# A change to a kernel

A Trainium2 kernel in raw Bass. Each change is traced through the code before it is run; then its result is given, and at the end why.

## The inputs

From the reference program:

~~~python
kernel_name = 'mk_adaln_attn_ffn_d1_seqx_r8_685fd6'
~~~

The reference program's inputs, by name, type and shape:

~~~text
x: float32 [128, 32, 256]
cond_2048: float32 [128, 256]
L0_cond_W_ih: float32 [256, 768]
L0_cond_W_hh: float32 [256, 768]
L0_cond_b_ih: float32 [768]
L0_cond_b_hh: float32 [768]
L0_attn_Wq: float32 [256, 256]
L0_attn_bq: float32 [256]
L0_attn_Wk: float32 [256, 256]
L0_attn_bk: float32 [256]
L0_attn_Wv: float32 [256, 256]
L0_attn_bv: float32 [256]
L0_attn_Wo: float32 [256, 256]
L0_attn_bo: float32 [256]
L0_cond2_coupling: float32 [256, 256]
L0_cond2_bias: float32 [256]
L0_ffn_w_gate: float32 [832, 256]
L0_ffn_w_up: float32 [832, 256]
L0_ffn_w_down: float32 [256, 832]
~~~

## The kernel

This version passes the check below. Parts that the changes do not touch are left out, as marked.

~~~python
from contextlib import ExitStack
import concourse.bass as bass
from concourse import mybir
F32 = mybir.dt.float32
BF16 = mybir.dt.bfloat16
ALU = mybir.AluOpType
ACT = mybir.ActivationFunctionType
X = mybir.AxisListType.X
T = 32
B = 128
NI = 832
NK = 7
DT = 0.01
EPSILON = 0.08
ALPHA = 0.7
BETA = 0.8
CLAMP = 20.0
MAGIC = 12582912.0
TINY = 1e-5
class Engine:
    def __init__(self, name, sem):
        self.name, self.sem, self.count, self.todo, self.seen = name, sem, 0, [], {}
    def __call__(self, make, *waits, inc=True):
        need = []
        for w in waits:
            if w is not None and self.seen.get(id(w[0]), 0) < w[1]:
                self.seen[id(w[0])] = w[1]
# ... lines 28 to 32 left out
    def run(self, eng):
        for make, need, inc in self.todo:
            for sem, value in need:
                eng.wait_ge(sem, value)
            ins = make(eng)
            if inc:
                ins.then_inc(self.sem, 1)
def build(nc, xT, condT, wih, whh, bih, bhh, wq, wk, wv, wo, bqkvo, coupT, cbias, wgT, wuT, wdT, out):
# ... lines 41 to 43 left out
    A = K1 * BETA
    SH = ALPHA / BETA
    with ExitStack() as ctx:
        def sb(name, shape, dt=F32):
            return ctx.enter_context(nc.sbuf_tensor(name, shape, dt))
        def sem(name):
            return ctx.enter_context(nc.semaphore(name))
        PS = ctx.enter_context(nc.psum_tensor("PS", [128, 8, 512], F32))
        x_s = sb("x_s", [128, 2, T * B])
        h_s = sb("h_s", [128, 2, T * B])
        q_s = sb("q_s", [128, 2, T * B])
        k_s = sb("k_s", [128, 2, T * B])
        x1n = k_s[:, :, :].rearrange("p c n -> p (c n)").rearrange("p (t d) -> p t d", d=256)
        cond = sb("cond", [128, 2, B])
        wrk = sb("wrk", [128, 4864])
        coup = sb("coup", [128, 2, 256])
        wo_s = sb("wo_s", [128, 2, 256])
        wqkv = sb("wqkv", [128, 3, 2, 256])
        bi = sb("bi", [128, 6])
        bh = sb("bh", [128, 6])
        bg = sb("bg", [128, 6])
        ba = sb("ba", [128, 4, 2])
        cb = sb("cb", [128, 2])
        ident = sb("ident", [128, 128])
        identb = sb("identb", [128, 128], BF16)
        ones = sb("ones", [128, 128])
        wg_q = sb("wg_q", [128, 2, NI], BF16)
        wu_q = sb("wu_q", [128, 2, NI], BF16)
        wd_q = sb("wd_q", [128, NK, 256], BF16)
        wsum = sb("wsum", [128, 4])
        wmean = sb("wmean", [128, 4])
        wscale = sb("wscale", [128, 4])
        big = sb("big", [128, 9216])
        s_pe, s_act, s_dve, s_pool = sem("s_pe"), sem("s_act"), sem("s_dve"), sem("s_pool")
        PE, AC, DV, PO = (Engine("tensor", s_pe), Engine("scalar", s_act),
                          Engine("vector", s_dve), Engine("gpsimd", s_pool))
        SP = Engine("sync", None)
        dma_sems = []
        def load(dst, src, *waits):
            s = sem(f"ld{len(dma_sems)}")
            dma_sems.append(s)
            SP(lambda e: e.dma_start(dst, src).then_inc(s, 16), *waits, inc=False)
            return (s, 16)
        kp = lambda d: d.rearrange("(k p) n -> p k n", p=128)
        xv = xT.rearrange("(k p) t b -> p k t b", p=128)
        whh_s = wrk[:, 0:1536].rearrange("p (k n) -> p k n", k=2)
        wih_s = wrk[:, 1536:3072].rearrange("p (k n) -> p k n", k=2)
        l_wih = load(wih_s, kp(wih))
        l_x = []
        def load_x(n):
            dst = x_s[:, :, n * 512:(n + 1) * 512].rearrange("p k (t b) -> p k t b", b=B)
            l_x.append([load(dst[:, k], xv[:, k, 4 * n:4 * n + 4, :]) for k in range(2)])
        load_x(0)
        l_bi, l_bh = load(bi[:, :], bih), load(bh[:, :], bhh)
        l_whh = load(whh_s, kp(whh))
        l_cond = load(cond[:, :, :], kp(condT))
        l_ba = load(ba[:, :, :], bqkvo)
        l_wqkv = [load(wqkv[:, i], kp(w)) for i, w in enumerate((wq, wk, wv))]
        load_x(1)
        wstage = wrk[:, 3072:3072 + 2 * NI]
        l_wg = load(wstage.rearrange("p (k n) -> p k n", k=2), kp(wgT))
        for n in range(2, 8):
            load_x(n)
        l_wo = load(wo_s[:, :, :], kp(wo))
        l_coup = load(coup[:, :, :], kp(coupT))
        l_cb = load(cb[:, :], cbias)
        t_o = PO(lambda e: e.memset(ones[:, :], 1.0))
        t_i = PO(lambda e: e.memset(ident[:, :], 0.0))
        t_id = PO(lambda e: e.affine_select(out=ident[:, :], in_=ident[:, :], compare_op=ALU.not_equal, fill=1.0,
                                            base=0, pattern=[[-1, 128]], channel_multiplier=1), t_i)
        t_idb = PO(lambda e: e.tensor_copy(identb[:, :], ident[:, :]), t_id)
        t_bg = DV(lambda e: e.tensor_tensor(bg[:, 0:4], bi[:, 0:4], bh[:, 0:4], ALU.add), l_bi, l_bh)
        t_bg = DV(lambda e: e.tensor_copy(bg[:, 4:6], bi[:, 4:6]), l_bi)
        def quantise(i, src, dst, loaded, size):
            t = DV(lambda e: e.tensor_reduce(wsum[:, i:i + 1], src, X, ALU.add, apply_absolute_value=True), loaded)
            t = PE(lambda e: e.matmul(PS[:, 7, i:i + 1], ones[:, :], wsum[:, i:i + 1], start=True, stop=True), t, t_o)
            t = DV(lambda e: e.tensor_scalar(wmean[:, i:i + 1], PS[:, 7, i:i + 1], 1.0 / size, TINY,
                                             ALU.mult, ALU.max), t)
            t = DV(lambda e: e.reciprocal(wscale[:, i:i + 1], wmean[:, i:i + 1]), t)
            t2 = DV(lambda e: e.tensor_scalar(dst, src, wscale[:, i:i + 1], 0.5, ALU.mult, ALU.is_gt), t)
            t1 = DV(lambda e: e.tensor_scalar(src, src, wscale[:, i:i + 1], -0.5, ALU.mult, ALU.is_lt), t2)
            return DV(lambda e: e.tensor_tensor(dst, dst, src, ALU.subtract), t1)
        gi = big[:, 0:6144].rearrange("p (r m n) -> p r m n", r=2, m=6)
        g_ar, g_r, g_u, g_v, g_n, g_az, g_z, g_o, g_zh, g_a, g_h0, g_h1 = (
            big[:, 6144 + 256 * i:6144 + 256 * (i + 1)] for i in range(12))
        bulk_free = [None] * 4
        bulk_n = [0]
        def bulk(weight, moving, evacuate, *waits):
            slot = bulk_n[0] % 4
            bulk_n[0] += 1
            bank = 3 + slot
            for k in range(2):
                t = PE(lambda e, k=k: e.matmul(PS[:, bank, :], weight(k), moving(k), start=k == 0, stop=k == 1),
                       bulk_free[slot], *waits, inc=k == 1)
            def later():
                bulk_free[slot] = evacuate(PS[:, bank, :], t)
                return bulk_free[slot]
            return later
        t_gi = {}
        gi_read = [None, None]
        def gi_unit(n, m):
            later = bulk(lambda k: wih_s[:, k, m * 128:(m + 1) * 128], lambda k: x_s[:, k, n * 512:(n + 1) * 512],
                           lambda p, t: AC(lambda e: e.activation(gi[:, n % 2, m, :], p, ACT.Identity,
                                                                  bias=bg[:, m:m + 1]), t, t_bg, gi_read[n % 2]),
                           l_wih, *l_x[n])
            def evac():
                t_gi[n] = later()
            return evac
        t_h = {}
        def qk_unit(n, i):
            w, m = divmod(i, 2)
            dst = (q_s, k_s)[w][:, m, :].rearrange("p (b t) -> p b t", t=T)[:, :, 4 * n:4 * n + 4]
            return bulk(lambda k: wqkv[:, w, k, m * 128:(m + 1) * 128], lambda k: hb[:, k, :, 4 * n:4 * n + 4],
                        lambda p, t: AC(lambda e: e.activation(dst, p.rearrange("p (b t) -> p b t", t=4),
                                                               ACT.Identity, bias=ba[:, w, m:m + 1]), t, l_ba),
                        l_wqkv[w], t_h[4 * n + 3])
        for m in range(6):
            gi_unit(0, m)()
        hprev = lambda k: cond[:, k, :]
        hfull = cond[:, :, :]
        tk_prev = t_wz = None
        hb = h_s[:, :, :].rearrange("p k (b t) -> p k b t", t=T)
        t_hp = l_cond
        t_ar = t_az = t_u = None
        PR, PN, PZ = PS[:, 0, 0:256], PS[:, 1, 0:256], PS[:, 2, 0:256]
        two = lambda a: a.rearrange("p (m n) -> p m n", m=2)
        t_oz = None
        fill = []
        t_qk = None
        for t in range(T):
            n, col = t // 4, (t % 4) * B
            gis = gi[:, n % 2, :, col:col + B]
            tk = {}
            for name, bank, m0, free in (("r", 0, 0, t_ar), ("n", 1, 4, t_u), ("z", 2, 2, t_az)):
                for m in range(2):
                    for k in range(2):
                        tk[name] = PE(lambda e, bank=bank, m=m, m0=m0, k=k, hp=hprev: e.matmul(
                            PS[:, bank, m * 128:(m + 1) * 128], whh_s[:, k, (m0 + m) * 128:(m0 + m + 1) * 128],
                            hp(k), start=k == 0, stop=k == 1), free, t_hp, l_whh, inc=(m, k) == (1, 1))
            if t % 4 == 0:
                fill = [(gi_unit, n + 1, m) for m in range(6)] if n < 7 else []
                if n > 0:
                    fill = [f for i in range(4) for f in fill[i * 3 // 2:(i + 1) * 3 // 2] + [(qk_unit, n - 1, i)]]
            share = -(-len(fill) // (4 - t % 4))
            evacs = [f(*a) for f, *a in fill[:share]]
            fill = fill[share:]
            t_ar = DV(lambda e, g=gis: e.tensor_tensor(two(g_ar), two(PR), g[:, 0:2], ALU.add), tk["r"], t_gi[n])
            t_r = AC(lambda e: e.activation(g_r, g_ar, ACT.Sigmoid), t_ar)
            for m in range(2):
                t_u = DV(lambda e, m=m: e.scalar_tensor_tensor(
                    g_u[:, m * 128:(m + 1) * 128], PN[:, m * 128:(m + 1) * 128], bh[:, 4 + m:5 + m],
                    g_r[:, m * 128:(m + 1) * 128], ALU.add, ALU.mult), t_r, tk["n"])
            t_v = DV(lambda e, g=gis: e.tensor_tensor(two(g_v), two(g_u), g[:, 4:6], ALU.add), t_u)
            t_n = AC(lambda e: e.activation(g_n, g_v, ACT.Tanh), t_v)
            t_az = DV(lambda e, g=gis: e.tensor_tensor(two(g_az), two(PZ), g[:, 2:4], ALU.add), tk["z"], t_oz)
            gi_read[n % 2] = t_az
            t_z = AC(lambda e: e.activation(g_z, g_az, ACT.Sigmoid), t_az)
            t_oz = AC(lambda e: e.activation(g_o, g_az, ACT.Sigmoid, scale=-1.0), t_az)
            t_zh = PO(lambda e, hf=hfull: e.tensor_tensor(two(g_zh), two(g_z), hf, ALU.mult), t_z, t_hp)
            t_a = DV(lambda e: e.tensor_tensor(g_a, g_n, g_o, ALU.mult), t_n, t_oz)
            hnew = two((g_h0, g_h1)[t % 2])
            t_hp = DV(lambda e, hn=hnew: e.tensor_tensor(hn, two(g_a), two(g_zh), ALU.add), t_a, t_zh,
                      t_h.get(t - 2), tk_prev)
            tk_prev = tk["z"]
            t_h[t] = PO(lambda e, hn=hnew, t=t: e.tensor_copy(hb[:, :, :, t], hn), t_hp)
            hprev = lambda k, hn=hnew: hn[:, k]
            hfull = hnew
            for f in evacs:
                t_qk = f() or t_qk
            if t == 4:
                t_wg = quantise(0, wstage, wg_q[:, :, :].rearrange("p k n -> p (k n)"),
                                l_wg, NI * 256)
                l_wu = load(wstage.rearrange("p (k n) -> p k n", k=2), kp(wuT), t_wg)
            if t == 8:
                t_wu = quantise(1, wstage, wu_q[:, :, :].rearrange("p k n -> p (k n)"),
                                l_wu, NI * 256)
            if t == 8:
                wdst = wrk[:, 3072:3072 + 1792]
                t_wz = DV(lambda e: e.memset(wrk[64:128, 3072 + 1536:3072 + 1792], 0.0), t_wu)
                wdv = wdst.rearrange("p (k n) -> p k n", k=NK)
                l_wd = [load(wdv[:, 0:6], wdT[0:768, :].rearrange("(k p) n -> p k n", p=128), t_wu),
                        load(wdv[0:64, 6], wdT[768:832, :], t_wu)]
            if t == 13:
                DV(lambda e: e.tensor_scalar(wsum[:, 3:4], wsum[:, 0:1], 1.0, None, ALU.mult), t_wz, l_wd[0], l_wd[1])
                t_wd = quantise(2, wdst, wd_q[:, :, :].rearrange("p k n -> p (k n)"), l_wd[0], NI * 256)
        for i in range(4):
            t_qk = qk_unit(7, i)()
        Vs = [big[:, 1024 * r:1024 * (r + 1)].rearrange("p (g n) -> p g n", g=4) for r in range(2)]
        PT = [big[:, 2048 + 2048 * r:4096 + 2048 * r].rearrange("p (u n) -> p u n", u=16) for r in range(2)]
        Sc, Sm, Ee, Pn = (big[:, 6144 + 512 * i:6656 + 512 * i].rearrange("p (u n) -> p u n", u=16)
                          for i in range(4))
        mx, sm, ri = (big[:, 8192 + 16 * i:8208 + 16 * i] for i in range(3))
        t_old = [t_hp, gi_read[0], gi_read[1], t_oz, t_h[T - 1]]
        t_zero = [PO(lambda e, r=r: e.memset(PT[r][:, :, :], 0.0), *t_old) for r in range(2)]
        banks = PS[:, 0:4, :].rearrange("p g n -> p (g n)").rearrange("p (u n) -> p u n", u=16)
        feats = PS[:, 5:7, :].rearrange("p g n -> p (g n)").rearrange("p (g k n) -> p g k n", g=4, k=2)
        bc = lambda v: v.rearrange("p (u o) -> p u o", o=1).broadcast_to([128, 16, 32])
        quads = [slice(32 * j, 32 * j + 32) for j in range(4)]
        a_S, a_V, a_Vp, a_sc, a_sm, a_e, a_p, a_PT, a_pv, a_F, a_o = ({} for _ in range(11))
        def unit(g, hd):
            return (hd % 2) * 8 + g * 2 + hd // 2
        def a_scores(i):
            for g in range(4):
                for hd in range(4):
                    a, kk, cc, u = 64 * (hd % 2), hd // 2, (4 * i + g) * 128, unit(g, hd)
                    a_S[i] = PE(lambda e, a=a, kk=kk, cc=cc, u=u: e.matmul(
                        PS[:, u // 4, u % 4 * 128:(u % 4 + 1) * 128], q_s[a:a + 64, kk, cc:cc + 128],
                        k_s[a:a + 64, kk, cc:cc + 128], start=True, stop=True),
                        t_qk, t_az, bulk_free[0], a_sc.get(i - 1), inc=hd == 3 and g == 3)
        def a_values(i, hf):
            for g in (2 * hf, 2 * hf + 1):
                for k in range(2):
                    r = PE(lambda e, k=k, g=g: e.matmul(
                        PS[:, 4, (g % 2) * 256:(g % 2) * 256 + 256], h_s[:, k, (4 * i + g) * 128:(4 * i + g + 1) * 128],
                        wqkv[:, 2, k, :], start=k == 0, stop=k == 1), a_V.get("free"), t_h[T - 1], bulk_free[1],
                        l_wqkv[2], inc=k == 1)
            a_Vp[i, hf] = r
        def a_keep_values(i, hf):
            a_V["free"] = a_V[i] = AC(lambda e: e.activation(
                Vs[i % 2][:, 2 * hf:2 * hf + 2, :].rearrange("p g n -> p (g n)"), PS[:, 4, :], ACT.Copy),
                a_Vp[i, hf], a_pv.get(i - 2), *t_old)
        def a_keep_scores(i):
            for r in quads:
                a_sc[i] = AC(lambda e, r=r: e.activation(Sc[r], banks[r, :, r], ACT.Copy, scale=0.5),
                             a_S[i], a_sm.get(i - 1), *t_old)
        def a_maximum(i):
            r = DV(lambda e: e.tensor_reduce(mx, Sc, X, ALU.max), a_sc[i], *t_old)
            a_sm[i] = DV(lambda e: e.tensor_tensor(Sm, Sc, bc(mx), ALU.subtract), r, a_e.get(i - 1))
        def a_exp(i):
            a_e[i] = AC(lambda e: e.activation(Ee, Sm, ACT.Exp), a_sm[i], a_p.get(i - 1))
        def a_normal(i):
            r = DV(lambda e: e.tensor_reduce(sm, Ee, X, ALU.add), a_e[i])
            r = DV(lambda e: e.reciprocal(ri, sm), r)
            a_p[i] = DV(lambda e: e.tensor_tensor(Pn, Ee, bc(ri), ALU.mult), r)
        def a_turn(i):
            for r in quads:
                a_PT[i] = DV(lambda e, r=r: e.transpose(PT[i % 2][r, :, r], Pn[r, :, :]), a_p[i], t_zero[i % 2],
                             a_pv.get(i - 2))
        def a_feats(i):
            for g in range(4):
                for hd in range(4):
                    a, off = 64 * (hd % 2), ((g % 2) * 2 + hd // 2) * 128
                    a_pv[i] = PE(lambda e, a=a, g=g, hd=hd, off=off: e.matmul(
                        PS[a:a + 64, 5 + g // 2, off:off + 128], Vs[i % 2][:, g, hd * 64:(hd + 1) * 64],
                        PT[i % 2][:, unit(g, hd), :], start=True, stop=True),
                        a_PT[i], a_V[i], a_F.get(i - 1), bulk_free[2], bulk_free[3], inc=hd == 3 and g == 3)
        def a_keep_feats(i):
            for kk in range(2):
                a_F[i] = AC(lambda e, kk=kk: e.activation(
                    q_s[:, kk, i * 512:(i + 1) * 512].rearrange("p (g n) -> p g n", g=4), feats[:, :, kk, :],
                    ACT.Identity, bias=ba[:, 2, kk:kk + 1]), a_pv[i], a_S[i])
        def a_project(i, m):
            for k in range(2):
                r = PE(lambda e, k=k: e.matmul(
                    PS[:, 7, :], wo_s[:, k, m * 128:(m + 1) * 128], q_s[:, k, i * 512:(i + 1) * 512],
                    start=k == 0, stop=k == 1), a_F[i], a_o.get("free"), l_wo, t_wd, inc=k == 1)
            a_o[i, m] = r
        def a_add(i, m):
            xd = x_s[:, m, :].rearrange("p (t b) -> p t b", b=B)[:, :, 16 * i:16 * i + 16]
            a_o["free"] = DV(lambda e: e.scalar_tensor_tensor(
                xd, PS[:, 7, :].rearrange("p (b t) -> p t b", t=T), ba[:, 3, m:m + 1], xd,
                ALU.add, ALU.add), a_o[i, m])
        for i in range(10):
            now, one, two_ = i < 8, 0 <= i - 1 < 8, 0 <= i - 2 < 8
            if now:
                a_scores(i)
# ... lines 310 to 312 left out
            if now:
                a_keep_scores(i)
                a_keep_values(i, 0)
                a_values(i, 1)
                a_maximum(i)
                a_exp(i)
                a_keep_values(i, 1)
            if two_:
                a_add(i - 2, 0)
                a_project(i - 2, 1)
# ... lines 323 to 328 left out
            if one:
                a_feats(i - 1)
                a_keep_feats(i - 1)
        t_x1 = a_o["free"]
        t_cb = DV(lambda e: e.tensor_scalar(cb[:, :], cb[:, :], SH, None, ALU.subtract), l_cb)
        x1_bank, x1_done, t_dd = {}, {}, {}
        def x1_turn(n):
            bank = 2 + n % 4
            for j in range(4):
                r = PE(lambda e, j=j: e.transpose(
                    PS[:, bank, j * 128:(j + 1) * 128], x_s[:, j % 2, (2 * n + j // 2) * B:(2 * n + j // 2 + 1) * B],
                    ident[:, :]), t_x1, x1_bank.get(n % 4), t_id, a_sc[7], a_V[7], a_F[7], inc=j == 3)
            x1_done[n] = r
        def x1_keep(n):
            bank = 2 + n % 4
            dst = x1n[:, 2 * n:2 * n + 2, :].rearrange("p t d -> p (t d)")
            x1_bank[n % 4] = AC(lambda e: e.activation(dst, PS[:, bank, :], ACT.Copy), x1_done[n], a_S[7])
        def drive(n):
            for k in range(2):
                t_dd[n] = AC(lambda e, k=k: e.activation(
                    x_s[:, k, n * 512:(n + 1) * 512], x_s[:, k, n * 512:(n + 1) * 512], ACT.Identity,
                    bias=cb[:, k:k + 1]), t_cb, x1_done[2 * n + 1])
# ... lines 351 to 353 left out
        for n in (0, 1):
            x1_keep(n)
        def PQ(make, *waits):
            return PO(make, *waits, (s_pool, PO.count))
        pos = [0]
        h_all = h_s[:, :, :].rearrange("p k n -> p (k n)")
        def take(n):
            if pos[0] < 8192 < pos[0] + n:
                pos[0] = 8192
            a, at = (h_all, pos[0]) if pos[0] < 8192 else (big, pos[0] - 8192)
            pos[0] += n
            return a[:, at:at + n]
        qn = [take(256) for _ in range(3)]
        pn = [take(256) for _ in range(2)]
        qs = [take(256) for _ in range(3)]
# ... lines 369 to 371 left out
        G = [take(256) for _ in range(2)]
# ... lines 373 to 385 left out
        qiT = [take(128).bitcast(BF16).rearrange("p (k n) -> p k n", k=2) for _ in range(2)]
        hq = take(NI // 2).bitcast(BF16)
        hqT = take(NK * 64).bitcast(BF16).rearrange("p (k n) -> p k n", k=NK)
        assert pos[0] <= 8192 + 9216
        n2 = 1 - A + A * A
        pc = 1 - (A / 3) * (1 + 2 * (1 - A) + 2 * n2 + (1 - 2 * A * n2))
        qc = (K1 / 3) - (A / 3) * (2 * K1 - 2 * A * K1 + 2 * A * A * K1)
        cA, cB, cC = coups
        t_old = (s_act, AC.count)
        t_mag = DV(lambda e: e.memset(mag, MAGIC), t_old, (s_pe, PE.count))
        for dst, f in ((cA, c), (cB, 2 * c), (cC, c / 3)):
            t_cp = DV(lambda e, dst=dst, f=f: e.tensor_scalar(dst, coup[:, :, :], f, None, ALU.mult), l_coup, t_mag)
        for name, f in (("q2", -2 * c * K1), ("Z", -1 / 3), ("q3", (2 - 2 * c * K1) / 3)):
            t_cp = DV(lambda e, name=name, f=f: e.tensor_scalar(idents[name], ident[:, :], f, None, ALU.mult), t_id)
        condf = cond[:, :, :].rearrange("p k n -> p (k n)")
# ... lines 401 to 404 left out
        L = {}
        F = [{} for _ in range(T)]
        def scales(src, base, w0, n, ready, keep):
            col = lambda i, n=1: sm_[:, base + i:base + i + n]
            t = {}
            def biggest():
                t[0] = DV(lambda e: e.tensor_reduce(col(0), src, X, ALU.max, apply_absolute_value=True), ready())
            def inverse():
                t[1] = DV(lambda e: e.tensor_scalar(col(0), col(0), TINY, 1.0 / 127.0, ALU.max, ALU.mult), t[0])
            def scale():
                t[2] = DV(lambda e: e.reciprocal(col(1), col(0)), t[1])
            def factors():
                t[3] = DV(lambda e: e.tensor_scalar(col(2, n), wmean[:, w0:w0 + n], col(0), None, ALU.mult), t[1])
                keep(t[0], t[2], t[3])
# ... lines 419 to 428 left out
        def f_scale_q(t):
            def keep(read, s1, d1):
                F[t]["s1"], F[t]["d1"] = s1, d1
            b6 = L["b6"]
            parts = scales(pq, 4 * (t % 4), 0, 2, lambda: b6, keep)
            def biggest():
                parts[0]()
                L["sc"] = (s_dve, DV.count)
            return [biggest] + parts[1:]
        def f_mult_q(t):
            L["qf"] = F[t]["qf"] = AC(lambda e: e.activation(
                qf, pq, ACT.Identity, scale=sm_[:, 4 * (t % 4) + 1:4 * (t % 4) + 2], bias=mag[:, 0:1]),
                F[t]["s1"], t_mag, L.get("qi"), L["b6"])
        def f_round_q(t):
            L["qi"] = F[t]["qi"] = DV(lambda e: e.tensor_scalar(qi, qf, MAGIC, None, ALU.subtract), F[t]["qf"],
                                      L.get("qiTp"))
# ... lines 445 to 449 left out
        def f_keep_qi(t):
            L["qiT"] = F[t]["qiT"] = AC(lambda e: e.activation(
                qiT[t % 2], pqi.rearrange("p (k n) -> p k n", k=2), ACT.Copy), L["b6"], L.get("sc"),
                L.get(("up", t % 2)))
# ... lines 454 to 461 left out
        def f_silu(t):
            L["sg"] = F[t]["sg"] = AC(lambda e: e.activation(
                half(sg), pg, ACT.Silu, scale=sm_[:, 4 * (t % 4) + 2:4 * (t % 4) + 3]), F[t]["g"], F[t]["d1"],
                L.get("hN"))
# ... lines 466 to 473 left out
        def f_mult_h(t):
            L["hN"] = F[t]["hN"] = DV(lambda e: e.scalar_tensor_tensor(
                half(hN), pu, sm_[:, 4 * (t % 4) + 3:4 * (t % 4) + 4], half(sg), ALU.mult, ALU.mult),
                F[t]["u"], F[t]["sg"], L.get("hf"))
        def f_scale_h(t):
            def keep(read, s2, d2):
                F[t]["s2"], F[t]["d2"] = s2, d2
            return scales(hN, 16 + 4 * (t % 4), 2, 1, lambda: F[t]["hN"], keep)
        def f_mult_hs(t):
            L["hf"] = F[t]["hf"] = AC(lambda e: e.activation(
                hf, hN, ACT.Identity, scale=sm_[:, 17 + 4 * (t % 4):18 + 4 * (t % 4)], bias=mag[:, 0:1]),
                F[t]["s2"], L.get("hq"))
        def f_round_h(t):
            L["hq"] = F[t]["hq"] = AC(lambda e: e.activation(hq, hf, ACT.Copy, bias=-MAGIC), F[t]["hf"],
                                      L.get("hqTp"))
# ... lines 489 to 504 left out
        def f_out(t):
            o = ob[t % 2]
            L["o"] = DV(lambda e: e.scalar_tensor_tensor(o, po, sm_[:, 18 + 4 * (t % 4):19 + 4 * (t % 4)],
                                                         x1n[:, t, :], ALU.mult, ALU.add),
                        F[t]["down"], F[t]["d2"], L.get(("out", t % 2)))
            SP(lambda e: e.dma_start(out[:, t, :], o).then_inc(s_out[t % 2], 16), L["o"], inc=False)
            L["out", t % 2] = (s_out[t % 2], 16 * (t // 2 + 1))
        s_out = [sem("s_out0"), sem("s_out1")]
        PLAN = {"v": {1: f_scale_q, 4: f_round_q, 10: f_mult_h, 11: f_scale_h, 17: f_out},
                "a": {2: f_mult_q, 6: f_keep_qi, 8: f_silu, 12: f_mult_hs, 13: f_round_h, 15: f_keep_h},
                "p": {0: f_turn_q, 5: f_turn_qi, 7: f_gate, 9: f_up, 14: f_turn_h, 16: f_down}}
        def fillers(engine, slot, among=()):
            mine = []
            for k in sorted(PLAN[engine], reverse=True):
# ... lines 519 to 530 left out
        R = {}
        for t in range(T):
# ... lines 533 to 535 left out
            for s in range(4):
# ... lines 537 to 545 left out
                V = {}
                def stt(name, out, x, f, y, *waits, op=ALU.mult, then=ALU.add):
                    def go():
                        V[name] = DV(lambda e: e.scalar_tensor_tensor(out, x, f, y, op, then),
                                     *[w() if callable(w) else w for w in waits])
                    return go
                sub = 3.0 if s < 3 else 3.0 + 3.0 / c
# ... lines 553 to 562 left out
                    def clip_p(px=px):
                        V["p"] = DV(lambda e: e.tensor_scalar(px, pz, CLAMP - SH, -CLAMP - SH, ALU.min, ALU.max),
                                    R["qp", (t - 1) % 3], V["pz"])
# ... lines 566 to 577 left out
                else:
                    bases = [("Z", Z, t_Z), ("q3", qs[1], t_q3)]
                def add(m, i, n, w, x, *waits):
                    return PE(lambda e: e.matmul(PS[:, m, 0:128], w, x[:, 0:128], start=i == 0, stop=i == n - 1),
                              *waits, ps_read[m] if i == 0 else None, inc=i == n - 1)
                cm = lambda a, m: a[:, m * 128:(m + 1) * 128]
                n = 2 + len(bases)
# ... lines 585 to 618 left out
                if s == 1:
                    t_q3 = nt[1]
                def linear(dst, x, f, y, *waits):
                    r = PQ(lambda e: e.tensor_scalar(s3, x, f, 0.0, ALU.mult, ALU.add), *waits)
                    return r, PQ(lambda e: e.tensor_tensor(dst, s3, y, ALU.add))
# ... lines 624 to 652 left out
        for slot in range(4 * T, 4 * T + 18):
# ... lines 654 to 659 left out
            def body(eng, E=E):
                E.run(eng)
            {"tensor": block.tensor, "scalar": block.scalar, "vector": block.vector, "gpsimd": block.gpsimd,
             "sync": block.sync}[E.name](body)
def kernel(x, cond_2048, L0_cond_W_ih, L0_cond_W_hh, L0_cond_b_ih, L0_cond_b_hh, L0_attn_Wq, L0_attn_bq,
# ... lines 665 to 670 left out
    def cols(b):
        return np.asarray(b).reshape(-1, 128).T
# ... lines 673 to 685 left out
    args = [nc.dram_tensor(k, v.shape, mb.dt.from_np(v.dtype), kind="ExternalInput").ap() for k, v in arrays.items()]
    out = nc.dram_tensor("out", (128, 32, 256), mb.dt.float32, kind="ExternalOutput").ap()
# ... lines 688 to 691 left out
~~~

## The check

Each version is built for the chip and then run in the instruction-level simulator with its race detector on. The run must end, and the outputs must be finite and agree with the reference within bounds. A version can fail by a data race, a semaphore race, a deadlock, NaN or inf, wrong values, a read of memory that it has not written, or a refusal by the build. The simulator fills memory that was never written with NaN and refuses most reads of bytes that still belong to an earlier tile.

## Change 1, to the kernel above

~~~diff
--- before.py
+++ after.py
@@ -3,6 +3,7 @@
 from concourse import mybir
 F32 = mybir.dt.float32
 BF16 = mybir.dt.bfloat16
+F32R = mybir.dt.float32r
 ALU = mybir.AluOpType
 ACT = mybir.ActivationFunctionType
 X = mybir.AxisListType.X
@@ -55,10 +56,9 @@
         k_s = sb("k_s", [128, 2, T * B])
         x1n = k_s[:, :, :].rearrange("p c n -> p (c n)").rearrange("p (t d) -> p t d", d=256)
         cond = sb("cond", [128, 2, B])
-        wrk = sb("wrk", [128, 4864])
-        coup = sb("coup", [128, 2, 256])
-        wo_s = sb("wo_s", [128, 2, 256])
-        wqkv = sb("wqkv", [128, 3, 2, 256])
+        wrk = sb("wrk", [128, 1536])
+        wv_s = sb("wv_s", [128, 2, 256])
+        part = sb("part", [128, 9216])
         bi = sb("bi", [128, 6])
         bh = sb("bh", [128, 6])
         bg = sb("bg", [128, 6])
@@ -67,13 +67,10 @@
         ident = sb("ident", [128, 128])
         identb = sb("identb", [128, 128], BF16)
         ones = sb("ones", [128, 128])
-        wg_q = sb("wg_q", [128, 2, NI], BF16)
-        wu_q = sb("wu_q", [128, 2, NI], BF16)
-        wd_q = sb("wd_q", [128, NK, 256], BF16)
         wsum = sb("wsum", [128, 4])
         wmean = sb("wmean", [128, 4])
         wscale = sb("wscale", [128, 4])
-        big = sb("big", [128, 9216])
+        big = sb("big", [128, 8256])
         s_pe, s_act, s_dve, s_pool = sem("s_pe"), sem("s_act"), sem("s_dve"), sem("s_pool")
         PE, AC, DV, PO = (Engine("tensor", s_pe), Engine("scalar", s_act),
                           Engine("vector", s_dve), Engine("gpsimd", s_pool))
@@ -86,27 +83,33 @@
             return (s, 16)
         kp = lambda d: d.rearrange("(k p) n -> p k n", p=128)
         xv = xT.rearrange("(k p) t b -> p k t b", p=128)
-        whh_s = wrk[:, 0:1536].rearrange("p (k n) -> p k n", k=2)
-        wih_s = wrk[:, 1536:3072].rearrange("p (k n) -> p k n", k=2)
+        halves = lambda a: a.rearrange("p (k n) -> p k n", k=2)
+        whh_s = halves(wrk[:, :])
+        wih_s = halves(k_s[:, 0, 0:1536])
+        wqk_s = k_s[:, 1, 0:1024].rearrange("p (w k n) -> p w k n", w=2, k=2)
         l_wih = load(wih_s, kp(wih))
         l_x = []
-        def load_x(n):
+        def load_x(n, *waits):
             dst = x_s[:, :, n * 512:(n + 1) * 512].rearrange("p k (t b) -> p k t b", b=B)
-            l_x.append([load(dst[:, k], xv[:, k, 4 * n:4 * n + 4, :]) for k in range(2)])
-        load_x(0)
+            return [load(dst[:, k], xv[:, k, 4 * n:4 * n + 4, :], *waits) for k in range(2)]
+        l_x.append(load_x(0))
         l_bi, l_bh = load(bi[:, :], bih), load(bh[:, :], bhh)
         l_whh = load(whh_s, kp(whh))
         l_cond = load(cond[:, :, :], kp(condT))
         l_ba = load(ba[:, :, :], bqkvo)
-        l_wqkv = [load(wqkv[:, i], kp(w)) for i, w in enumerate((wq, wk, wv))]
-        load_x(1)
-        wstage = wrk[:, 3072:3072 + 2 * NI]
-        l_wg = load(wstage.rearrange("p (k n) -> p k n", k=2), kp(wgT))
+        l_wqk = [load(wqk_s[:, i], kp(w)) for i, w in enumerate((wq, wk))]
+        l_wv = load(wv_s[:, :, :], kp(wv))
+        l_x.append(load_x(1))
         for n in range(2, 8):
-            load_x(n)
-        l_wo = load(wo_s[:, :, :], kp(wo))
-        l_coup = load(coup[:, :, :], kp(coupT))
+            l_x.append(load_x(n))
         l_cb = load(cb[:, :], cbias)
+        raw = lambda a: a.bitcast(F32R)
+        wo_s = halves(wrk[:, 832:1344])
+        coup = halves(h_s[:, 0, 832:1344])
+        wg_q = halves(wrk[:, 0:832].bitcast(BF16))
+        wu_q = halves(h_s[:, 0, 0:832].bitcast(BF16))
+        wd_q = h_s[:, 0, 1344:2240].bitcast(BF16).rearrange("p (k n) -> p k n", k=NK)
+        stages = [k_s[:, 0, 0:1792], k_s[:, 1, 0:1792], h_s[:, 1, 0:1792]]
         t_o = PO(lambda e: e.memset(ones[:, :], 1.0))
         t_i = PO(lambda e: e.memset(ident[:, :], 0.0))
         t_id = PO(lambda e: e.affine_select(out=ident[:, :], in_=ident[:, :], compare_op=ALU.not_equal, fill=1.0,
@@ -114,51 +117,100 @@
         t_idb = PO(lambda e: e.tensor_copy(identb[:, :], ident[:, :]), t_id)
         t_bg = DV(lambda e: e.tensor_tensor(bg[:, 0:4], bi[:, 0:4], bh[:, 0:4], ALU.add), l_bi, l_bh)
         t_bg = DV(lambda e: e.tensor_copy(bg[:, 4:6], bi[:, 4:6]), l_bi)
-        def quantise(i, src, dst, loaded, size):
-            t = DV(lambda e: e.tensor_reduce(wsum[:, i:i + 1], src, X, ALU.add, apply_absolute_value=True), loaded)
-            t = PE(lambda e: e.matmul(PS[:, 7, i:i + 1], ones[:, :], wsum[:, i:i + 1], start=True, stop=True), t, t_o)
-            t = DV(lambda e: e.tensor_scalar(wmean[:, i:i + 1], PS[:, 7, i:i + 1], 1.0 / size, TINY,
-                                             ALU.mult, ALU.max), t)
-            t = DV(lambda e: e.reciprocal(wscale[:, i:i + 1], wmean[:, i:i + 1]), t)
-            t2 = DV(lambda e: e.tensor_scalar(dst, src, wscale[:, i:i + 1], 0.5, ALU.mult, ALU.is_gt), t)
-            t1 = DV(lambda e: e.tensor_scalar(src, src, wscale[:, i:i + 1], -0.5, ALU.mult, ALU.is_lt), t2)
-            return DV(lambda e: e.tensor_tensor(dst, dst, src, ALU.subtract), t1)
-        gi = big[:, 0:6144].rearrange("p (r m n) -> p r m n", r=2, m=6)
-        g_ar, g_r, g_u, g_v, g_n, g_az, g_z, g_o, g_zh, g_a, g_h0, g_h1 = (
-            big[:, 6144 + 256 * i:6144 + 256 * (i + 1)] for i in range(12))
-        bulk_free = [None] * 4
+        a_o = {}
+        def quantise(i, src, dst, free, *loaded):
+            t = {}
+            def mean():
+                r = DV(lambda e: e.tensor_reduce(wsum[:, i:i + 1], src, X, ALU.add, apply_absolute_value=True),
+                       *loaded)
+                t[0] = PE(lambda e: e.matmul(PS[:, 7, i:i + 1], ones[:, :], wsum[:, i:i + 1], start=True, stop=True),
+                          r, t_o, a_o.get("free"))
+                kept.append(keep)
+            def keep():
+                kept.clear()
+                a_o["free"] = t[3] = DV(lambda e: e.tensor_scalar(wmean[:, i:i + 1], PS[:, 7, i:i + 1],
+                                                               1.0 / (NI * 256), TINY, ALU.mult, ALU.max), t[0])
+            def scale():
+                for f in list(kept):
+                    f()
+                r = DV(lambda e: e.reciprocal(wscale[:, i:i + 1], wmean[:, i:i + 1]), t[3])
+                t[1] = DV(lambda e: e.tensor_scalar(dst, src, wscale[:, i:i + 1], 0.5, ALU.mult, ALU.is_gt), r, free())
+            def lower():
+                t[2] = DV(lambda e: e.tensor_scalar(src, src, wscale[:, i:i + 1], -0.5, ALU.mult, ALU.is_lt), t[1])
+            def difference():
+                t_wq[i] = DV(lambda e: e.tensor_tensor(dst, dst, src, ALU.subtract), t[2])
+            return [mean, scale, lower, difference]
+        t_wq = {}
+        kept = []
+        gi = big[:, 0:3072].rearrange("p (r m n) -> p r m n", r=2, m=6)
+        g_r, g_u, g_az, g_z, g_o, g_zh, g_h0, g_h1 = (
+            big[:, 3072 + 256 * i:3328 + 256 * i] for i in range(8))
+        wih_hi, wih_lo = (halves(part[:, 1536 * i:1536 * (i + 1)]) for i in range(2))
+        wqk_hi, wqk_lo = (part[:, 3072 + 1024 * i:4096 + 1024 * i].rearrange("p (w k n) -> p w k n", w=2, k=2)
+                          for i in range(2))
+        x_hi, x_lo = ([halves(part[:, at + 512 * r:at + 512 * (r + 1)]) for r in range(2)] for at in (5120, 6144))
+        h_hi, h_lo = ([halves(part[:, at + 512 * r:at + 512 * (r + 1)]) for r in range(2)] for at in (7168, 8192))
+        bulk_free = [None] * 5
         bulk_n = [0]
-        def bulk(weight, moving, evacuate, *waits):
-            slot = bulk_n[0] % 4
+        def bulk(passes, n, evacuate, *waits):
+            slot = bulk_n[0] % 5
             bulk_n[0] += 1
-            bank = 3 + slot
-            for k in range(2):
-                t = PE(lambda e, k=k: e.matmul(PS[:, bank, :], weight(k), moving(k), start=k == 0, stop=k == 1),
-                       bulk_free[slot], *waits, inc=k == 1)
+            p = PS[:, 3 + slot, 0:n]
+            for i, (weight, moving) in enumerate(passes):
+                t = PE(lambda e, i=i, w=weight, x=moving: e.matmul(p, w, x, start=i == 0, stop=i == len(passes) - 1),
+                       bulk_free[slot], *waits, inc=i == len(passes) - 1)
             def later():
-                bulk_free[slot] = evacuate(PS[:, bank, :], t)
+                bulk_free[slot] = evacuate(p, t)
                 return bulk_free[slot]
-            return later
-        t_gi = {}
+            return later, t
+        t_gi, t_xs, x_read = {}, {}, {}
         gi_read = [None, None]
+        def split_x(n, c0, size, hi_engine, lo_engine):
+            xs = x_s[:, :, n * 256 + c0:n * 256 + c0 + size]
+            hi, lo = (a[n % 2][:, :, c0:c0 + size] for a in (x_hi, x_lo))
+            if hi_engine is AC:
+                r = AC(lambda e: e.activation(raw(hi), xs, ACT.Copy), *l_x[n // 2], x_read.get(n - 2))
+            else:
+                r = hi_engine(lambda e: e.tensor_copy(raw(hi), xs), *l_x[n // 2], x_read.get(n - 2))
+            t_xs[n] = lo_engine(lambda e: e.tensor_tensor(raw(lo), xs, hi, ALU.subtract), r)
         def gi_unit(n, m):
-            later = bulk(lambda k: wih_s[:, k, m * 128:(m + 1) * 128], lambda k: x_s[:, k, n * 512:(n + 1) * 512],
-                           lambda p, t: AC(lambda e: e.activation(gi[:, n % 2, m, :], p, ACT.Identity,
-                                                                  bias=bg[:, m:m + 1]), t, t_bg, gi_read[n % 2]),
-                           l_wih, *l_x[n])
+            ms, ns = slice(m * 128, (m + 1) * 128), slice(n * 256, (n + 1) * 256)
+            if n == 0:
+                passes = [(wih_s[:, k, ms], x_s[:, k, ns]) for k in range(2)]
+                waits = [l_wih, *l_x[0]]
+            else:
+                passes = [(raw(w[:, k, ms]), raw(x[:, k, :])) for k in range(2)
+                          for w, x in ((wih_lo, x_hi[n % 2]), (wih_hi, x_lo[n % 2]), (wih_hi, x_hi[n % 2]))]
+                waits = [t_wih, t_xs[n]]
+            later, x_read[n] = bulk(passes, 256,
+                                    lambda p, t: AC(lambda e: e.activation(gi[:, n % 2, m, :], p, ACT.Identity,
+                                                                           bias=bg[:, m:m + 1]),
+                                                    t, t_bg, gi_read[n % 2]), *waits)
             def evac():
                 t_gi[n] = later()
             return evac
         t_h = {}
-        def qk_unit(n, i):
+        h_read = {}
+        def qk_unit(j, i):
             w, m = divmod(i, 2)
-            dst = (q_s, k_s)[w][:, m, :].rearrange("p (b t) -> p b t", t=T)[:, :, 4 * n:4 * n + 4]
-            return bulk(lambda k: wqkv[:, w, k, m * 128:(m + 1) * 128], lambda k: hb[:, k, :, 4 * n:4 * n + 4],
-                        lambda p, t: AC(lambda e: e.activation(dst, p.rearrange("p (b t) -> p b t", t=4),
-                                                               ACT.Identity, bias=ba[:, w, m:m + 1]), t, l_ba),
-                        l_wqkv[w], t_h[4 * n + 3])
+            ms = slice(m * 128, (m + 1) * 128)
+            dst = (q_s, k_s)[w][:, m, :].rearrange("p (b t) -> p t b", t=T)[:, 2 * j:2 * j + 2, :]
+            lo, hi = h_lo[j % 2], h_hi[j % 2]
+            passes = [(raw(a[:, k, ms]), raw(x[:, k, :])) for k in range(2)
+                      for a, x in ((wqk_lo[:, w], hi), (wqk_hi[:, w], lo), (wqk_hi[:, w], hi))]
+            later, h_read[j] = bulk(passes, 256,
+                                    lambda p, t: AC(lambda e: e.activation(dst, p.rearrange("p (t b) -> p t b", t=2),
+                                                                           ACT.Identity, bias=ba[:, w, m:m + 1]),
+                                                    t, l_ba), t_wqk, t_hs[2 * j + 1])
+            return later
+        t_wh = DV(lambda e: e.tensor_copy(raw(wih_hi), wih_s), l_wih)
         for m in range(6):
             gi_unit(0, m)()
+        split_x(1, 0, 256, DV, DV)
+        t_wih = DV(lambda e: e.tensor_tensor(raw(wih_lo), wih_s, wih_hi, ALU.subtract), t_wh)
+        r = DV(lambda e: e.tensor_copy(raw(wqk_hi), wqk_s), *l_wqk)
+        t_wqk = DV(lambda e: e.tensor_tensor(raw(wqk_lo), wqk_s, wqk_hi, ALU.subtract), r)
+        t_hs = {}
         hprev = lambda k: cond[:, k, :]
         hfull = cond[:, :, :]
         tk_prev = t_wz = None
@@ -168,10 +220,9 @@
         PR, PN, PZ = PS[:, 0, 0:256], PS[:, 1, 0:256], PS[:, 2, 0:256]
         two = lambda a: a.rearrange("p (m n) -> p m n", m=2)
         t_oz = None
-        fill = []
         t_qk = None
         for t in range(T):
-            n, col = t // 4, (t % 4) * B
+            n, col = t // 2, t % 2 * B
             gis = gi[:, n % 2, :, col:col + B]
             tk = {}
             for name, bank, m0, free in (("r", 0, 0, t_ar), ("n", 1, 4, t_u), ("z", 2, 2, t_az)):
@@ -180,66 +231,57 @@
                         tk[name] = PE(lambda e, bank=bank, m=m, m0=m0, k=k, hp=hprev: e.matmul(
                             PS[:, bank, m * 128:(m + 1) * 128], whh_s[:, k, (m0 + m) * 128:(m0 + m + 1) * 128],
                             hp(k), start=k == 0, stop=k == 1), free, t_hp, l_whh, inc=(m, k) == (1, 1))
-            if t % 4 == 0:
-                fill = [(gi_unit, n + 1, m) for m in range(6)] if n < 7 else []
+            if t % 2 == 0:
+                left = [(gi_unit, n + 1, m) for m in range(6)] if n < 15 else []
                 if n > 0:
-                    fill = [f for i in range(4) for f in fill[i * 3 // 2:(i + 1) * 3 // 2] + [(qk_unit, n - 1, i)]]
-            share = -(-len(fill) // (4 - t % 4))
-            evacs = [f(*a) for f, *a in fill[:share]]
-            fill = fill[share:]
-            t_ar = DV(lambda e, g=gis: e.tensor_tensor(two(g_ar), two(PR), g[:, 0:2], ALU.add), tk["r"], t_gi[n])
-            t_r = AC(lambda e: e.activation(g_r, g_ar, ACT.Sigmoid), t_ar)
+                    left = [f for i in range(4) for f in left[i * 3 // 2:(i + 1) * 3 // 2] + [(qk_unit, n - 1, i)]]
+                fill, left = left[:(len(left) + 1) // 2], left[(len(left) + 1) // 2:]
+            else:
+                fill = left
+            evacs = [f(*a) for f, *a in fill]
+            t_ar = DV(lambda e, g=gis: e.tensor_tensor(two(g_r), two(PR), g[:, 0:2], ALU.add), tk["r"], t_gi[n])
+            t_r = AC(lambda e: e.activation(g_r, g_r, ACT.Sigmoid), t_ar)
             for m in range(2):
                 t_u = DV(lambda e, m=m: e.scalar_tensor_tensor(
                     g_u[:, m * 128:(m + 1) * 128], PN[:, m * 128:(m + 1) * 128], bh[:, 4 + m:5 + m],
                     g_r[:, m * 128:(m + 1) * 128], ALU.add, ALU.mult), t_r, tk["n"])
-            t_v = DV(lambda e, g=gis: e.tensor_tensor(two(g_v), two(g_u), g[:, 4:6], ALU.add), t_u)
-            t_n = AC(lambda e: e.activation(g_n, g_v, ACT.Tanh), t_v)
+            t_v = DV(lambda e, g=gis: e.tensor_tensor(two(g_u), two(g_u), g[:, 4:6], ALU.add), t_u)
+            t_n = AC(lambda e: e.activation(g_u, g_u, ACT.Tanh), t_v)
             t_az = DV(lambda e, g=gis: e.tensor_tensor(two(g_az), two(PZ), g[:, 2:4], ALU.add), tk["z"], t_oz)
             gi_read[n % 2] = t_az
             t_z = AC(lambda e: e.activation(g_z, g_az, ACT.Sigmoid), t_az)
             t_oz = AC(lambda e: e.activation(g_o, g_az, ACT.Sigmoid, scale=-1.0), t_az)
             t_zh = PO(lambda e, hf=hfull: e.tensor_tensor(two(g_zh), two(g_z), hf, ALU.mult), t_z, t_hp)
-            t_a = DV(lambda e: e.tensor_tensor(g_a, g_n, g_o, ALU.mult), t_n, t_oz)
+            t_a = DV(lambda e: e.tensor_tensor(g_u, g_u, g_o, ALU.mult), t_n, t_oz)
             hnew = two((g_h0, g_h1)[t % 2])
-            t_hp = DV(lambda e, hn=hnew: e.tensor_tensor(hn, two(g_a), two(g_zh), ALU.add), t_a, t_zh,
+            t_hp = DV(lambda e, hn=hnew: e.tensor_tensor(hn, two(g_u), two(g_zh), ALU.add), t_a, t_zh,
                       t_h.get(t - 2), tk_prev)
             tk_prev = tk["z"]
             t_h[t] = PO(lambda e, hn=hnew, t=t: e.tensor_copy(hb[:, :, :, t], hn), t_hp)
+            hi, lo = (a[t // 2 % 2][:, :, t % 2 * B:(t % 2 + 1) * B] for a in (h_hi, h_lo))
+            r = AC(lambda e, hn=hnew, hi=hi: e.activation(raw(hi), hn, ACT.Copy), t_hp, h_read.get(t // 2 - 2))
+            t_hs[t] = PO(lambda e, hn=hnew, hi=hi, lo=lo: e.tensor_tensor(raw(lo), hn, hi, ALU.subtract), r)
             hprev = lambda k, hn=hnew: hn[:, k]
             hfull = hnew
             for f in evacs:
                 t_qk = f() or t_qk
-            if t == 4:
-                t_wg = quantise(0, wstage, wg_q[:, :, :].rearrange("p k n -> p (k n)"),
-                                l_wg, NI * 256)
-                l_wu = load(wstage.rearrange("p (k n) -> p k n", k=2), kp(wuT), t_wg)
-            if t == 8:
-                t_wu = quantise(1, wstage, wu_q[:, :, :].rearrange("p k n -> p (k n)"),
-                                l_wu, NI * 256)
-            if t == 8:
-                wdst = wrk[:, 3072:3072 + 1792]
-                t_wz = DV(lambda e: e.memset(wrk[64:128, 3072 + 1536:3072 + 1792], 0.0), t_wu)
-                wdv = wdst.rearrange("p (k n) -> p k n", k=NK)
-                l_wd = [load(wdv[:, 0:6], wdT[0:768, :].rearrange("(k p) n -> p k n", p=128), t_wu),
-                        load(wdv[0:64, 6], wdT[768:832, :], t_wu)]
-            if t == 13:
-                DV(lambda e: e.tensor_scalar(wsum[:, 3:4], wsum[:, 0:1], 1.0, None, ALU.mult), t_wz, l_wd[0], l_wd[1])
-                t_wd = quantise(2, wdst, wd_q[:, :, :].rearrange("p k n -> p (k n)"), l_wd[0], NI * 256)
+            if n < 14:
+                split_x(n + 2, t % 2 * B, B, AC, PO)
         for i in range(4):
-            t_qk = qk_unit(7, i)()
+            t_qk = qk_unit(15, i)()
+        l_wo = load(wo_s, kp(wo), tk["z"])
         Vs = [big[:, 1024 * r:1024 * (r + 1)].rearrange("p (g n) -> p g n", g=4) for r in range(2)]
         PT = [big[:, 2048 + 2048 * r:4096 + 2048 * r].rearrange("p (u n) -> p u n", u=16) for r in range(2)]
         Sc, Sm, Ee, Pn = (big[:, 6144 + 512 * i:6656 + 512 * i].rearrange("p (u n) -> p u n", u=16)
                           for i in range(4))
         mx, sm, ri = (big[:, 8192 + 16 * i:8208 + 16 * i] for i in range(3))
-        t_old = [t_hp, gi_read[0], gi_read[1], t_oz, t_h[T - 1]]
+        t_old = [t_hp, gi_read[0], gi_read[1], t_oz, t_h[T - 1], t_hs[T - 1], h_read[15]]
         t_zero = [PO(lambda e, r=r: e.memset(PT[r][:, :, :], 0.0), *t_old) for r in range(2)]
         banks = PS[:, 0:4, :].rearrange("p g n -> p (g n)").rearrange("p (u n) -> p u n", u=16)
         feats = PS[:, 5:7, :].rearrange("p g n -> p (g n)").rearrange("p (g k n) -> p g k n", g=4, k=2)
         bc = lambda v: v.rearrange("p (u o) -> p u o", o=1).broadcast_to([128, 16, 32])
         quads = [slice(32 * j, 32 * j + 32) for j in range(4)]
-        a_S, a_V, a_Vp, a_sc, a_sm, a_e, a_p, a_PT, a_pv, a_F, a_o = ({} for _ in range(11))
+        a_S, a_V, a_Vp, a_sc, a_sm, a_e, a_p, a_PT, a_pv, a_F = ({} for _ in range(10))
         def unit(g, hd):
             return (hd % 2) * 8 + g * 2 + hd // 2
         def a_scores(i):
@@ -255,8 +297,8 @@
                 for k in range(2):
                     r = PE(lambda e, k=k, g=g: e.matmul(
                         PS[:, 4, (g % 2) * 256:(g % 2) * 256 + 256], h_s[:, k, (4 * i + g) * 128:(4 * i + g + 1) * 128],
-                        wqkv[:, 2, k, :], start=k == 0, stop=k == 1), a_V.get("free"), t_h[T - 1], bulk_free[1],
-                        l_wqkv[2], inc=k == 1)
+                        wv_s[:, k, :], start=k == 0, stop=k == 1), a_V.get("free"), t_h[T - 1], bulk_free[1],
+                        l_wv, inc=k == 1)
             a_Vp[i, hf] = r
         def a_keep_values(i, hf):
             a_V["free"] = a_V[i] = AC(lambda e: e.activation(
@@ -293,16 +335,23 @@
                     q_s[:, kk, i * 512:(i + 1) * 512].rearrange("p (g n) -> p g n", g=4), feats[:, :, kk, :],
                     ACT.Identity, bias=ba[:, 2, kk:kk + 1]), a_pv[i], a_S[i])
         def a_project(i, m):
+            for f in list(kept):
+                f()
             for k in range(2):
                 r = PE(lambda e, k=k: e.matmul(
                     PS[:, 7, :], wo_s[:, k, m * 128:(m + 1) * 128], q_s[:, k, i * 512:(i + 1) * 512],
-                    start=k == 0, stop=k == 1), a_F[i], a_o.get("free"), l_wo, t_wd, inc=k == 1)
+                    start=k == 0, stop=k == 1), a_F[i], a_o.get("free"), bulk_free[4], l_wo, inc=k == 1)
             a_o[i, m] = r
+        a_add_last = [None]
         def a_add(i, m):
             xd = x_s[:, m, :].rearrange("p (t b) -> p t b", b=B)[:, :, 16 * i:16 * i + 16]
-            a_o["free"] = DV(lambda e: e.scalar_tensor_tensor(
+            a_add_last[0] = a_o["free"] = DV(lambda e: e.scalar_tensor_tensor(
                 xd, PS[:, 7, :].rearrange("p (b t) -> p t b", t=T), ba[:, 3, m:m + 1], xd,
                 ALU.add, ALU.add), a_o[i, m])
+        steps = []
+        def step():
+            if steps:
+                steps.pop(0)()
         for i in range(10):
             now, one, two_ = i < 8, 0 <= i - 1 < 8, 0 <= i - 2 < 8
             if now:
@@ -316,6 +365,7 @@
                 a_values(i, 1)
                 a_maximum(i)
                 a_exp(i)
+                step()
                 a_keep_values(i, 1)
             if two_:
                 a_add(i - 2, 0)
@@ -329,7 +379,22 @@
             if one:
                 a_feats(i - 1)
                 a_keep_feats(i - 1)
-        t_x1 = a_o["free"]
+            step()
+            if i == 3:
+                l_coup = load(coup, kp(coupT), a_Vp[3, 1])
+                part_of = lambda a: halves(a[:, 0:2 * NI])
+                l_w = [load(part_of(stages[0]), kp(wgT), a_S[3]), load(part_of(stages[1]), kp(wuT), a_S[3])]
+                wdv = stages[2].rearrange("p (k n) -> p k n", k=NK)
+                l_wd = [load(wdv[:, 0:6], wdT[0:768, :].rearrange("(k p) n -> p k n", p=128), a_Vp[3, 1]),
+                        load(wdv[0:64, 6], wdT[768:832, :], a_Vp[3, 1])]
+                t_wz = DV(lambda e: e.memset(stages[2][64:128, 1536:1792], 0.0), a_Vp[3, 1])
+                flat = lambda a: a.rearrange("p k n -> p (k n)")
+                steps = (quantise(0, stages[0][:, 0:2 * NI], flat(wg_q), lambda: tk["z"], l_w[0]) +
+                         quantise(1, stages[1][:, 0:2 * NI], flat(wu_q), lambda: a_Vp[3, 1], l_w[1]) +
+                         quantise(2, stages[2], flat(wd_q), lambda: a_Vp[4, 1], t_wz, *l_wd))
+        t_x1 = a_add_last[0]
+        while steps:
+            step()
         t_cb = DV(lambda e: e.tensor_scalar(cb[:, :], cb[:, :], SH, None, ALU.subtract), l_cb)
         x1_bank, x1_done, t_dd = {}, {}, {}
         def x1_turn(n):
@@ -342,7 +407,7 @@
         def x1_keep(n):
             bank = 2 + n % 4
             dst = x1n[:, 2 * n:2 * n + 2, :].rearrange("p t d -> p (t d)")
-            x1_bank[n % 4] = AC(lambda e: e.activation(dst, PS[:, bank, :], ACT.Copy), x1_done[n], a_S[7])
+            x1_bank[n % 4] = AC(lambda e: e.activation(dst, PS[:, bank, :], ACT.Copy), x1_done[n], a_S[7], t_wq[0], t_wq[1])
         def drive(n):
             for k in range(2):
                 t_dd[n] = AC(lambda e, k=k: e.activation(
@@ -356,13 +421,17 @@
         def PQ(make, *waits):
             return PO(make, *waits, (s_pool, PO.count))
         pos = [0]
-        h_all = h_s[:, :, :].rearrange("p k n -> p (k n)")
+        areas = [q_s[:, :, :].rearrange("p k n -> p (k n)"),
+                 h_s[:, :, :].rearrange("p k n -> p (k n)")[:, 2240:8192], big[:, :]]
+        sizes = [8192, 5952, 8256]
         def take(n):
-            if pos[0] < 8192 < pos[0] + n:
-                pos[0] = 8192
-            a, at = (h_all, pos[0]) if pos[0] < 8192 else (big, pos[0] - 8192)
+            if pos[0] + n > sizes[0]:
+                areas.pop(0)
+                sizes.pop(0)
+                pos[0] = 0
+            at = pos[0]
             pos[0] += n
-            return a[:, at:at + n]
+            return areas[0][:, at:at + n]
         qn = [take(256) for _ in range(3)]
         pn = [take(256) for _ in range(2)]
         qs = [take(256) for _ in range(3)]
@@ -386,7 +455,6 @@
         qiT = [take(128).bitcast(BF16).rearrange("p (k n) -> p k n", k=2) for _ in range(2)]
         hq = take(NI // 2).bitcast(BF16)
         hqT = take(NK * 64).bitcast(BF16).rearrange("p (k n) -> p k n", k=NK)
-        assert pos[0] <= 8192 + 9216
         n2 = 1 - A + A * A
         pc = 1 - (A / 3) * (1 + 2 * (1 - A) + 2 * n2 + (1 - 2 * A * n2))
         qc = (K1 / 3) - (A / 3) * (2 * K1 - 2 * A * K1 + 2 * A * A * K1)
@@ -394,7 +462,7 @@
         t_old = (s_act, AC.count)
         t_mag = DV(lambda e: e.memset(mag, MAGIC), t_old, (s_pe, PE.count))
         for dst, f in ((cA, c), (cB, 2 * c), (cC, c / 3)):
-            t_cp = DV(lambda e, dst=dst, f=f: e.tensor_scalar(dst, coup[:, :, :], f, None, ALU.mult), l_coup, t_mag)
+            t_cp = DV(lambda e, dst=dst, f=f: e.tensor_scalar(dst, coup, f, None, ALU.mult), l_coup, t_mag)
         for name, f in (("q2", -2 * c * K1), ("Z", -1 / 3), ("q3", (2 - 2 * c * K1) / 3)):
             t_cp = DV(lambda e, name=name, f=f: e.tensor_scalar(idents[name], ident[:, :], f, None, ALU.mult), t_id)
         condf = cond[:, :, :].rearrange("p k n -> p (k n)")
~~~

### Trace

1. Hunks in order.
- F32R is added.
- SBUF tensors: `wrk` shrinks to 1536, `wv_s` and `part` (9216) are new, `coup`, `wo_s`, `wqkv` and the `w*_q` tensors go, and `big` becomes 8256.
- Loads: `wih_s` and `wqk_s` lie in `k_s`. `wo_s` and `wg_q` lie in `wrk`. `coup`, `wu_q`, `wd_q` and stage 2 lie in `h_s`, and stages 0 and 1 in `k_s`.
- `quantise` becomes four closures plus a deferred `keep`. It writes bank 7 and touches `a_o["free"]`.
- Bulk work uses five slots (banks 3 to 7), with N=256 and hi/lo passes.
- The gate buffers merge in `big`. `split_x` and the hi/lo split of h are new.
- Attention: `l_wo` is late, `step()` is called twice per trip, and loads start at i=3. `x1_keep` waits on `t_wq`.
- `take` walks `q_s`, then `h_s` from 2240, then `big`.

2. Space, in bytes per partition. The four large tensors take 131072, `cond` 1024, `wrk` 6144, `wv_s` 2048, `part` 36864, `big` 33024, `ident`, `identb` and `ones` 1280, and the small columns 152. The sum is 211608 against about 208 KiB. It fits by 1384. `mx`, `sm`, `ri` end at 8192+48=8240, inside 8256.

3. Does a k_s write destroy `wih_s` or `wqk_s` early? The first evacuation into `k_s` comes from `qk_unit(0, 2)`, whose matmul waits `t_wqk`. That is the last of four DV instructions reading both weights, and `gi_unit(0, m)` reads `wih_s` on PE before it. The evacuation waits for that PE count, so the alias closes.

4. Bulk slots. For n=1 the list has 6+4=10 items, cut into 5 and 5. Five calls use slots 0..4 once each before `for f in evacs` refills `bulk_free`. For n=0 the halves are 3 and 3, for n=15 they are 2 and 2. No slot is taken twice before its evacuation.

5. Rings. `split_x(n + 2, ...)` writes ring n%2 and waits `x_read.get(n)`, set by `gi_unit(n, 5)` one period earlier. At n=0 it waits on x_read[0], set from the direct passes. For h, t=4 writes `h_hi[0]` and waits `h_read.get(0)`, set at t=3 by the last `qk_unit(0, 3)`. The lo parts follow on PO behind `r`. Every F32R operand read by PE (`raw(...)`) was written under `raw`, from a DV, AC or PO instruction in SBUF. The lo subtract reads hi as fp32 after `r`.

6. Merged gates. `t_v` reads and writes `g_u` behind `t_u`, `t_n` behind `t_v`, `t_a` behind `t_n`, and `t_hp` behind `t_a`. The next `t_u` waits `tk["n"]`, whose matmul waits `t_hp`. As for `g_h0`: the AC hi copy at t precedes `t_n` of t+2 on AC, and `t_hs[t]` precedes `t_zh` of t+2 on PO. Both are waited for before `t_hp` of t+2 writes. Closed.

7. Late aliases. `a_scores(3)` reads `k_s` to column 2048, and the stage loads of 1664 columns wait `a_S[3]`. `a_values(3, 1)` ends the reads of `h_s` below 2048, covering stage 2 (0:1792), `coup` (832:1344) and `wu_q` (0:832). `wd_q` reaches 2240, and its writer waits `a_Vp[4, 1]`. `wo_s` waits the last `tk["z"]`. `x1_keep` waits `t_wq[0], t_wq[1]`, set because `while steps: step()` precedes it. All hold.

8. `take`: the first 8192 columns are packed as before. The rest, at most 9216, go into 5952+8256. The first shown write there, `t_mag`, waits for AC and PE counts that cover `a_project(7, 1)`.

9. Bank 7 during attention. `a_project(i, m)` fills `PS[:, 7, :]`, and `a_add(i, m)` reads all 512 columns and then sets `a_o["free"]`. `mean` also writes bank 7: `e.matmul(PS[:, 7, i:i + 1], ones...)`, waiting on `r, t_o, a_o.get("free")`. Can `mean` fall between a project and its add?

10. Lines 310 to 312 and 323 to 328 are left out, so the place of `a_project(i - 2, 0)` has to come from the printed lines. It needs `a_F[i - 2]`, stored by `a_keep_feats` at the end of trip i-1. After that only `step()` and the i==3 block are printed in that trip. `a_add(i - 2, 0)` looks up `a_o[i - 2, 0]` as the first line of the printed `if two_:`. Between those points only lines 310 to 312 are unprinted, so `a_project(i - 2, 0)` is traced before `a_keep_scores(i)`.

11. Trip 3: `step()` at the end finds an empty list, then `steps` is filled. Trip 4: `a_project(2, 0)` is traced, then `a_maximum(4)`, `a_exp(4)`, `step()`. The first element popped is `mean` of quantise 0. Only afterwards comes `a_add(2, 0)`.

12. The order on each engine in trip 4:
- PE: project(2,0) into bank 7, values(4,1), the mean matmul into `PS[:, 7, 0:1]`.
- DV: maximum(4), the `tensor_reduce` giving `r`, `a_add(2, 0)` reading `PS[:, 7, :]`.
The mean matmul waits for `r`, before `a_add(2, 0)`. Its `a_o.get("free")` is still the ticket of `a_add(1, 1)`, from trip 3. `a_add(2, 0)` waits `a_o[2, 0]`, the PE count of the project, below the mean's. Neither waits for the other.

13. Does the deferred `keep` order them? `kept` is flushed at the head of `a_project(2, 1)`, which protects the mean's value from the next project. It lies after `a_add(2, 0)` on DV and puts nothing ahead of the mean matmul. PE may therefore write column 0 of bank 7 while DV reads it. The Trainium skill's PSUM page states that a TensorE write with a VectorE read on one bank and quadrant at once is a collision. With `start=True` the column's projection would also be replaced.

14. Other trips. i=5 runs `lower` and `difference`, harmless to PSUM. i=6 pops the mean of quantise 1 in the middle, between project(4,0) and add(4,0), with the same missing order on column 1. i=8 has no middle step because `now` is false; the mean of quantise 2 comes at the end.

15. Weighing: the recurrence, the aliases and the space hold on paper. The unordered pair of step 12 exists on every schedule and is met in trip 4, ahead of any output comparison. Wrong values in one column would be only its later consequence. The forecast is a data race in PSUM bank 7 between the mean matmul and `a_add(2, 0)`.

Verdict before the run: it fails with a data race (chance of passing: 6 in 100).

### Result

The version failed with a data race.

~~~text
PsumBankConflict: PSUM bank conflict (core 0): PE WRITE(PS) and the earlier DVE READ(PS) both use PSUM bank 7, partitions 0-31, and nothing orders them: the earlier instruction is DVE instruction #277 and engine PE is only synchronized with DVE instructions through #276.
Prior Instruction I-6995 : DVE TensorScalarPtr wait:S[s_pe]>=287 out=[dt.float32@x_s_set+32:[[8192, 128], [128, 32], [1, 16]]] in=[dt.float32@PS_set+3584:[[4096, 128], [1, 32], [32, 16]], dt.float32@ba_set+6:[[8, 128], [1, 1]], dt.float32@x_s_set+32:[[8192, 128], [128, 32], [1, 16]]] op0=AluOpType.add reverse0=False op1=AluOpType.add reverse1=False apply_transpose=False is_tensor_scalar_addr=False is_scalar_tensor_tensor=True is_tensor_tensor_scan=False negate_second_output=False  update:S[s_dve]++1
Current Instruction I-1811 :  PE Matmult wait:S[s_dve]>=276 out=[dt.float32@PS_set+3584:[[4096, 128], [1, 1]]] in=[dt.float32@wsum_set:[[4, 128], [1, 1]], dt.float32@ones_set:[[128, 128], [1, 128]]] start_tensor_calc=True stop_tensor_calc=True tile_size=(128, 128) tile_position=(0, 0)  update:S[s_pe]++1
~~~

## Trying a fix

Step 12 found this. Matmult I-1811 is the mean write to bank 7, synchronized with DVE through #276; I-6995, DVE #277, is `a_add(2, 0)`. The middle `step()` must follow `a_add(i - 2, 0)` and precede `a_project(i - 2, 1)`, which flushes `kept`; this also cures trip 6.

~~~diff
--- before.py
+++ after.py
@@ -366,8 +366,9 @@
                 a_maximum(i)
                 a_exp(i)
-                step()
                 a_keep_values(i, 1)
             if two_:
                 a_add(i - 2, 0)
+                if now:
+                    step()
                 a_project(i - 2, 1)
             if now:
~~~

The mean's reduce now follows the add on DV, so the matmul that waits for it comes after the bank 7 read. The next project flushes `keep` and waits for it. The closures keep their trips, and no wait cycle appears. Space is unchanged. The risks are the trip 8 mean, whose preceding add is likely in lines 323 to 328, and late reuse of `q_s` and `h_s` behind left-out lines. These weigh less than the closed order. Chance of passing: 80 in 100.

The patched version passed the check.

The run confirms the order in bank 7, together with the space and the later reuse, in the simulator; the patched version was not run on a chip. It cures the fault and keeps the change, giving up the overlap of the mean matmul with `a_add(i - 2, 0)`. Trip 6 was not tested alone. "must follow `a_add(i - 2, 0)` and precede `a_project(i - 2, 1)`" is too strong: the `mean` at the end of trip 8 follows `a_project(6, 1)` and passes. That `a_add(6, 1)` comes before this `mean`, which the forecast calls "likely", rests on left-out lines.

## Why change 1 failed

The rule that decides the case is in the message and on the Trainium skill's PSUM page: a TensorE write and a VectorE read of one bank and quadrant must be ordered. Before the change, bulk work used banks 3 to 6 and `a_project` waited for `t_wd`, so quantise had finished with bank 7.

A chip would be harmed: the skill page reports an error status and wrong reads for such an overlap, and the matmul can replace column 0 of the projection before the add reads it.

The trace in hindsight. The forecast was right, by the real cause. Steps 11 and 12 decided it.

Step 2 is false: "the small columns 152" should be 160 (72+32+8+48), so "The sum is 211608" should be 211616, and "It fits by 1384" should be about 1,200, counted from about 212,800. In step 1, "`step()` is called twice per trip" holds only while `now` is true; trips 8 and 9 call it once, as step 14 says for trip 8.

Step 10 placed `a_project(i - 2, 0)` by inference around left-out lines; the named add and its wait on PE agree with it. The `a_add(1, 1)` ticket in step 12 also rests on left-out lines.

The second site in step 14, quantise 1 in trip 6, had the same missing order; the patched version moves that step behind its add too. Its result supports the steps on aliases and rings, and that the tensors fit, in the simulator.

To carry over. When work that writes a PSUM bank is spread into small steps between a matmul and its evacuation, check at each insertion point whether the bank's "free" ticket already names the pending reader or still an older one, and, if an older one, whether another wait orders the write after that reader.
